# A change to a kernel

A Trainium2 kernel in Tile for eight cores. Each change is traced through the code before it is run; then its result is given, and at the end why.

## The inputs

From the reference program:

~~~python
kernel_name = 'mk_seq_postln_d1_jaxref_r8_d1ba2f'
_drawn_inputs = setup_float32
def setup_float32(seed: int=0):
    np.random.seed(seed)
    _w = jnp.asarray
    def _L0_attn_setup():
        import jax, jax.numpy as jnp
        import numpy as np
        HIDDEN = 512
        NUM_HEADS = 32
        HEAD_DIM = HIDDEN // NUM_HEADS
        def _fp8_roundtrip(x):
            return x.astype(jnp.float8_e4m3fn).astype(jnp.float32)
        key = jax.random.key(0)
        ks = jax.random.split(key, 10)
        B, S = (2, 512)
        hidden_states = jax.random.normal(ks[0], (B, S, HIDDEN), dtype=jnp.float32)
        scale = 0.02
        def lin(kw, kb):
            w = jax.random.normal(kw, (HIDDEN, HIDDEN), dtype=jnp.float32) * scale
            b = jax.random.normal(kb, (HIDDEN,), dtype=jnp.float32) * scale
            return (w, b)
        wq, bq = lin(ks[1], ks[2])
        wk, bk = lin(ks[3], ks[4])
        wv, bv = lin(ks[5], ks[6])
        wl, bl = lin(ks[7], ks[8])
        wq, bq = (_fp8_roundtrip(wq), _fp8_roundtrip(bq))
        wk, bk = (_fp8_roundtrip(wk), _fp8_roundtrip(bk))
        wv, bv = (_fp8_roundtrip(wv), _fp8_roundtrip(bv))
        return {'hidden_states': hidden_states, 'wq': wq, 'bq': bq, 'wk': wk, 'bk': bk, 'wv': wv, 'bv': bv, 'wl': wl, 'bl': bl}
    _L0_attn_in = _L0_attn_setup()
    def _L0_ffn_setup():
        import jax, jax.numpy as jnp
        import numpy as np
        import math
        B, S, IN, OUT = (4, 256, 512, 512)
        E, R, K = (8, 64, 128)
        SCALE = 64.0 / 64.0
        MULTIPLIER = 1.0
        key = jax.random.key(0)
        ks = jax.random.split(key, 6)
        return {'x': jax.random.normal(ks[0], (B, S, IN), jnp.float32), 'W_org': jax.random.normal(ks[1], (OUT, IN), jnp.float32) * 0.02, 'lora_down': jax.random.normal(ks[2], (E, IN, R), jnp.float32) * 0.02, 'lora_up': jax.random.normal(ks[3], (E, R, OUT), jnp.float32) * 0.02, 'lora_keys': jax.random.normal(ks[4], (E, K), jnp.float32), 'Wq': jax.random.normal(ks[5], (K, IN), jnp.float32) * 0.02}
    _L0_ffn_in = _L0_ffn_setup()
    _d = {'L0_attn_hidden_states': _L0_attn_in['hidden_states'], 'L0_attn_wq': _L0_attn_in['wq'], 'L0_attn_bq': _L0_attn_in['bq'], 'L0_attn_wk': _L0_attn_in['wk'], 'L0_attn_bk': _L0_attn_in['bk'], 'L0_attn_wv': _L0_attn_in['wv'], 'L0_attn_bv': _L0_attn_in['bv'], 'L0_attn_wl': _L0_attn_in['wl'], 'L0_attn_bl': _L0_attn_in['bl'], 'L0_ffn_W_org': _L0_ffn_in['W_org'], 'L0_ffn_lora_down': _L0_ffn_in['lora_down'], 'L0_ffn_lora_up': _L0_ffn_in['lora_up'], 'L0_ffn_lora_keys': _L0_ffn_in['lora_keys'], 'L0_ffn_Wq': _L0_ffn_in['Wq']}
    _x0 = _d['L0_attn_hidden_states']
    _d['L0_attn_hidden_states'] = jax.random.normal(jax.random.fold_in(jax.random.key(0), 1), (4, 256, 512), dtype=_x0.dtype)
    del _x0
    return _d
def setup_float32(seed=0):
    import zlib
    import numpy as np
    out = dict(_drawn_inputs(seed))
    spreads = {}
    factors = {'L0_attn_wq': 3.133,
     'L0_attn_bq': 8.0,
     'L0_attn_wk': 2.825,
     'L0_attn_bk': 8.0,
     'L0_attn_bv': 8.0,
     'L0_ffn_lora_keys': 8.0,
     'L0_ffn_Wq': 8.0}
    for name, (base, spread) in spreads.items():
        noise = np.random.default_rng([zlib.crc32(name.encode()), seed]).standard_normal(out[name].shape)
        drawn = base * np.exp(spread * noise) if base else spread * noise
        out[name] = jnp.asarray(drawn.astype(out[name].dtype))
    for name, factor in factors.items():
        out[name] = (out[name] * factor).astype(out[name].dtype)
    return out
def setup_inputs():
    return {k: jnp.asarray(v).astype(jnp.bfloat16) for k, v in setup_float32(0).items()}
~~~

## The kernel

This version passes the check below.

~~~python
from contextlib import ExitStack
from itertools import product
import concourse.bass as bass
import concourse.tile as tile
from concourse import mybir
from concourse.libnrt import get_dma_mask_from_physical, logical_to_physical_core_id
from concourse.masks import make_identity
BF = mybir.dt.bfloat16
F32 = mybir.dt.float32
ACT = mybir.ActivationFunctionType
ALU = mybir.AluOpType
AX = mybir.AxisListType
ET = mybir.EngineType
MESH = ("core_a", "core_b")
EPS = 1e-5
def input_shard_spec():
    return {"L0_attn_hidden_states": (MESH, "hbm", None)}
def _route(arm, rank):
    node = arm.logical - arm.logical % 8 + rank
    phys = logical_to_physical_core_id(node)
    return phys % 8, arm.pa.rid, get_dma_mask_from_physical(arm.pa.phys, phys)
def kernel(tc: tile.TileContext, ins: dict, outs: list) -> None:
    nc = tc.nc
    x_d = ins["L0_attn_hidden_states"][:].flatten_outer_dims()
    w_d = ins["L0_attn_wq"][:].rearrange("(p c) i -> p c i", c=4)
    wo_d = ins["L0_ffn_W_org"][:]
    down_d = ins["L0_ffn_lora_down"][:]
    up_d = ins["L0_ffn_lora_up"][:]
    keys_d = ins["L0_ffn_lora_keys"][:]
    fq_d = ins["L0_ffn_Wq"][:]
    out_d = outs[0][:].flatten_outer_dims()
    with tc.sbuf_pool(name="sb", bufs=1) as sb, tc.psum_pool(name="ps", bufs=1) as psp:
        keep = [psp.tile([128, 512], F32, name="bank%d" % b) for b in range(4)]
        early = tc.psum_pool(name="early", bufs=1)
        pool = early.__enter__()
        bank = [pool.tile([128, 512], F32, name="early%d" % b)[:] for b in range(4)]
        bank += [b[:] for b in keep]
        half = [b.bitcast(BF) for b in bank]
        recv = sb.tile([128, 8], F32, name="recv")
        gath = [sb.tile([128, 512], BF, name="gath%d" % r) for r in range(8)]
        mine = sb.tile([128, 512], BF, name="mine")
        coll = tc.collective(
            replica_groups=[list(range(8))],
            shared_outs=[recv[:]] + [g[:] for g in gath[1:]],
            sems=8,
        )
        order = tc.manual_schedule(engines={ET.PE, ET.Activation, ET.DVE, ET.SP, ET.Pool})
        with order, ExitStack() as stack:
            x = sb.tile([128, 512], BF, name="x")
            w0 = sb.tile([128, 4, 512], BF, name="w0")
            wt = {j: sb.tile([128, 4, 512], BF, name="wt%d" % j) for j in (1, 2)}
            wz = sb.tile([128, 512], BF, name="wz")
            nc.vector.memset(wz[:], 0.0)
            bias = [sb.tile([128, 512], BF, name="bias%d" % j) for j in range(3)]
            for j in range(3):
                nc.vector.memset(bias[j][:], 0.0)
            center = sb.tile([128, 128], BF, name="center")
            nc.vector.memset(center[:], -1.0 / 512.0)
            ident = sb.tile([128, 128], BF, name="ident")
            make_identity(nc, ident[:])
            nc.sync.dma_start(out=x[:], in_=x_d)
            for c in (slice(0, 1), slice(1, 2), slice(2, 4)):
                nc.sync.dma_start(out=w0[:, c], in_=w_d[:, c])
            nc.scalar.preload_act_table_set("natural_log_exp_and_others")
            for j, c in enumerate("qkv"):
                nc.gpsimd.dma_start(out=bias[j][0:1, :], in_=ins["L0_attn_b" + c][:].unsqueeze(0))
            fq = sb.tile([128, 512], BF, name="fq")
            keys = sb.tile([8, 128], BF, name="keys")
            wo = sb.tile([128, 4, 512], BF, name="wo")
            down = sb.tile([128, 8, 4, 64], BF, name="down")
            up = sb.tile([128, 4, 512], BF, name="up")
            for j, c in ((1, "k"), (2, "v")):
                nc.sync.dma_start_transpose(out=wt[j][:], in_=ins["L0_attn_w" + c][:])
            for c in range(4):
                nc.sync.dma_start(out=wo[:, c], in_=wo_d[c * 128 : c * 128 + 128])
            nc.sync.dma_start(out=fq[:], in_=fq_d)
            nc.sync.dma_start(out=keys[:], in_=keys_d)
            for e in (slice(0, 4), slice(4, 8)):
                nc.sync.dma_start(
                    out=down[:, e].rearrange("p e c r -> p e (c r)"),
                    in_=down_d[e].rearrange("e (p c) r -> p e (c r)", c=4),
                )
            for c in (slice(0, 2), slice(2, 4)):
                nc.sync.dma_start(
                    out=up[:, c],
                    in_=up_d.rearrange("e r o -> (e r) o").rearrange("(c p) o -> p c o", p=128)[:, c],
                )
            eps = sb.tile([128, 1], F32, name="eps")
            nc.vector.memset(eps[:], EPS)
            V = sb.tile([128, 32, 17], BF, name="V")
            nc.vector.memset(V[:, :, 16:17], 1.0)
            pmask = sb.tile([128, 2], F32, name="pmask")
            nc.vector.tensor_reduce(
                out=pmask[:],
                in_=ident[:].rearrange("p (a par d) -> p par a d", par=2, d=16),
                axis=AX.XY,
                op=ALU.add,
            )
            def vcopy(out, in_):
                nc.vector.tensor_copy(out=out, in_=in_)
            def acopy(out, in_):
                nc.scalar.copy(out=out, in_=in_)
            def busy(b, n, cols=512):
                for _ in range(n):
                    nc.tensor.matmul(
                        bank[b][:, 0:cols], lhsT=wz[:, 0:128], rhs=wz[:, 0:cols],
                        start=True, stop=True,
                    )
            PS = {(0, 0): 4, (0, 1): 5, (1, 0): 6, (1, 1): 7, (2, 0): 0, (2, 1): 1}
            TB = {(0, 0): 0, (0, 1): 2, (1, 0): 0, (1, 1): 2, (2, 0): 0, (2, 1): 2}
            ps = {
                key: bank[b][:, 0:256].rearrange("p (c n) -> p c n", c=2) for key, b in PS.items()
            }
            def bias_mm(j, hf, start):
                nc.tensor.matmul(
                    ps[j, hf],
                    lhsT=ident[:, 0:1].to_broadcast([128, 128]),
                    rhs=bias[j][:].rearrange("p (q c) -> p c q", c=4)[:, hf * 2 : hf * 2 + 2],
                    start=start,
                    stop=not start,
                )
            busy(7, 32, 64)
            xT = sb.tile([128, 4, 128], BF, name="xT")
            xTj = sb.tile([128, 4, 128], BF, name="xTj")
            hx = [half[b][:, 0:512].rearrange("p (c n) -> p c n", c=4) for b in range(8)]
            for ic in range(4):
                nc.tensor.transpose(
                    hx[4 + ic // 2][:, ic % 2, :], x[:, ic * 128 : (ic + 1) * 128], ident[:]
                )
            vcopy(xT[:, 0:2], hx[4][:, 0:2])
            acopy(xT[:, 2:4], hx[5][:, 0:2])
            for ic in range(4):
                nc.gpsimd.tensor_copy(
                    out=xTj[:, ic].rearrange("p (j tb r) -> p j tb r", j=4, tb=4),
                    in_=xT[:, ic].rearrange("p (tb j r) -> p j tb r", tb=4, j=4),
                )
            wT = {}
            def trans_w(j, hf):
                for g in range(8):
                        k, ic = (g // 4, g % 4) if hf == 0 else (g % 2, g // 2)
                        hb = half[TB[j, hf] + ic // 2].rearrange("p (i k m) -> p i k m", i=4, k=2)
                        nc.tensor.transpose(
                            hb[:, ic % 2, k, :],
                            w0[:, hf * 2 + k, ic * 128 : (ic + 1) * 128],
                            ident[:],
                        )
                wT[j, hf] = sb.tile([128, 4, 2, 128], BF, name="wT%d%d" % (j, hf))
            def evac_w(j, hf, part, eng=None):
                b = TB[j, hf] + part
                (eng or (vcopy, acopy)[part])(
                    wT[j, hf][:, part * 2 : part * 2 + 2].rearrange("p i k m -> p (i k m)"),
                    half[b][:, 0:512],
                )
            hd = [sb.tile([128, 32, 16], BF, name="hd%d" % j) for j in range(2)]
            def proj_mm(j, hf, first=False, last=True, ics=range(4)):
                for ic in ics:
                    nc.tensor.matmul(
                        ps[j, hf],
                        lhsT=(xTj if j == 2 else xT)[:, ic, :],
                        rhs=wT[j, hf][:, ic] if j == 0 else wt[j][:, ic].rearrange(
                            "p (q c) -> p c q", c=4
                        )[:, hf * 2 : hf * 2 + 2],
                        start=first and ic == 0,
                        stop=last and ic == 3,
                    )
            def proj_hd(j, hf):
                if j < 2:
                    out = hd[j][:, :, hf * 8 : hf * 8 + 8].rearrange("p t (c q) -> p c q t", c=2)
                else:
                    out = V[:, :, 0:16].rearrange("p t (q c) -> p c q t", c=4)
                    out = out[:, hf * 2 : hf * 2 + 2]
                high = half[PS[j, hf]][:, 1:512:2]
                nc.vector.transpose(
                    out=out, in_=high.rearrange("p (c h q) -> p c q h", c=2, q=4)
                )
            def dT(j, jj, b, k):
                nc.tensor.transpose(
                    hx[b][:, k, :],
                    hd[j][:, jj * 8 : jj * 8 + 8, :].rearrange("p t d -> p (t d)"),
                    ident[:],
                )
            trans_w(0, 0)
            evac_w(0, 0, 0)
            evac_w(0, 0, 1)
            busy(7, 1, 256)
            busy(7, 1, 64)
            trans_w(0, 1)
            evac_w(0, 1, 0, acopy)
            evac_w(0, 1, 1, vcopy)
            proj_mm(0, 0, first=True, last=False)
            bias_mm(0, 0, False)
            proj_hd(0, 0)
            proj_mm(0, 1, first=True, last=False)
            bias_mm(0, 1, False)
            proj_hd(0, 1)
            bias_mm(1, 0, True)
            proj_mm(1, 0)
            proj_hd(1, 0)
            bias_mm(1, 1, True)
            proj_mm(1, 1)
            proj_hd(1, 1)
            qs = sb.tile([128, 4, 4, 2, 32], BF, name="qs")
            hq = [hx[4 + g][:, 0:2].rearrange("p j (tb h) -> p j tb h", tb=4) for g in range(2)]
            for jj in range(4):
                dT(0, jj, 4 + jj // 2, jj % 2)
            for e in range(2):
                nc.vector.tensor_scalar(
                    out=qs[:, 0:2, :, e], in0=hq[0], scalar1=pmask[:, e : e + 1], scalar2=None,
                    op0=ALU.mult,
                )
                nc.scalar.activation(
                    qs[:, 2:4, :, e], hq[1], ACT.Copy, scale=pmask[:, e : e + 1]
                )
            ks = sb.tile([128, 4, 128], BF, name="ks")
            bias_mm(2, 0, True)
            for jj in range(4):
                dT(1, jj, 6 + jj // 2, jj % 2)
            vcopy(ks[:, 0:2], hx[6][:, 0:2])
            acopy(ks[:, 2:4], hx[7][:, 0:2])
            proj_mm(2, 0)
            proj_hd(2, 0)
            S = [bank[4 + rg] for rg in range(4)]
            for rg2, j, tb, rg1 in product(range(2), range(4), range(4), range(2)):
                rg = rg2 * 2 + rg1
                p, c = tb % 2 * 64, tb // 2 * 128 + j * 32
                nc.tensor.matmul(
                    S[rg][p : p + 64, c : c + 32],
                    lhsT=qs[rg * 32 : rg * 32 + 32, j, tb],
                    rhs=ks[rg * 32 : rg * 32 + 32, j, tb * 32 : tb * 32 + 32],
                    start=j == 0 and tb < 2,
                    stop=False,
                    skip_group_check=True,
                )
            nm = sb.tile([128, 4, 8], BF, name="nm")
            P = [sb.tile([128, 2, 128], BF, name="P%d" % rg) for rg in range(4)]
            PT = sb.tile([128, 4, 2, 128], BF, name="PT")
            def neg_max(rg):
                nc.vector.tensor_reduce(
                    out=nm[:, rg, :],
                    in_=S[rg][:, 0:256].rearrange("p (s t) -> p s t", t=32),
                    axis=AX.X,
                    op=ALU.max,
                    negate=True,
                )
            def sub_max(rg, act=True):
                nc.tensor.matmul(
                    S[rg][:, 0:256],
                    lhsT=ident[:],
                    rhs=nm[:, rg, :].unsqueeze(2).to_broadcast([128, 8, 32]),
                    start=False,
                    stop=True,
                    skip_group_check=True,
                )
                if act:
                    exp_p(rg)
            def exp_p(rg):
                nc.scalar.activation(
                    P[rg][:].rearrange("p b m -> p (b m)"), S[rg][:, 0:256], ACT.Exp, scale=0.25
                )
            def trans_p(rg):
                for e in range(2):
                    nc.tensor.transpose(hx[4 + rg][:, e, :], P[rg][:, e, :], ident[:])
            def context(rg):
                for e in range(2):
                    for tb in range(4):
                        for j in range(4):
                            a = rg * 2 + e
                            nc.tensor.matmul(
                                O[tb * 32 : tb * 32 + 32, j, a * 64 : a * 64 + 17],
                                lhsT=PT[j * 32 : j * 32 + 32, rg, tb // 2].rearrange(
                                    "p (g h) -> p g h", g=4
                                )[:, tb % 2 * 2 + e],
                                rhs=V[j * 32 : j * 32 + 32, tb * 8 + a, :],
                                start=True,
                                stop=True,
                            )
            bias_mm(2, 1, True)
            proj_mm(2, 1, ics=range(2))
            for rg in range(4):
                neg_max(rg)
                sub_max(rg)
                if rg < 2:
                    proj_mm(2, 1, ics=(rg + 2,))
            trans_p(0)
            trans_p(1)
            proj_hd(2, 1)
            early.__exit__(None, None, None)
            mid = tc.psum_pool(name="mid", bufs=1)
            O = mid.__enter__().tile([128, 4, 512], F32, name="O")
            vcopy(PT[:, 0], hx[4][:, 0:2])
            trans_p(2)
            vcopy(PT[:, 1], hx[5][:, 0:2])
            acopy(PT[:, 2], hx[6][:, 0:2])
            trans_p(3)
            vcopy(PT[:, 3], hx[7][:, 0:2])
            for rg in range(4):
                context(rg)
            cc = stack.enter_context(coll)
            sem_x, sem_g = cc.sems[0], cc.sems
            kps = bank[4][:, 256:272]
            for k in range(4):
                nc.tensor.matmul(
                    kps[:, k * 4 : k * 4 + 4],
                    lhsT=keys[:],
                    rhs=ident[0:8, (k // 2 + k) % 2 : 8 : 2],
                    start=True,
                    stop=True,
                )
            keysT = sb.tile([128, 2, 2, 4], BF, name="keysT")
            nc.scalar.activation(
                keysT[:].rearrange("p k m c -> p (k m c)"), kps, ACT.Copy,
                scale=128.0**-0.5 / 256.0,
            )
            xv = x[:].rearrange("p (h d) -> p h d", d=16)
            dh = [slice(0, 8), slice(8, 16)]
            Y = [keep[2 + hf][:, 0:256].rearrange("p (h d) -> p h d", d=8) for hf in range(2)]
            def trans_wo(c, b):
                for oc in range(4):
                    nc.tensor.transpose(hx[b][:, oc, :], wo[:, oc, c::4], ident[:])
            def evac_wo(c, b):
                acopy(woT[:, c], half[b][:, 0:512])
            for hf in range(2):
                nc.tensor.matmul(
                    Y[hf], lhsT=ident[:], rhs=xv[:, :, dh[hf]], start=True, stop=False
                )
            gps = keep[1][:, 320:384].rearrange("p (c e) -> p c e", c=4)
            gT = sb.tile([128, 4, 16], BF, name="gT")
            for c in range(4):
                nc.tensor.matmul(
                    gps[:, c, :],
                    lhsT=fq[:, c::4],
                    rhs=keysT[:].rearrange("p k m c -> p (k m c)"),
                    start=True,
                    stop=True,
                )
            acopy(gT[:], gps)
            woT = sb.tile([128, 4, 512], BF, name="woT")
            for c in range(2):
                trans_wo(c, 4 + c)
                evac_wo(c, 4 + c)
            high = O[:].rearrange("p j (a d) -> p (j a) d", d=64).bitcast(BF)[:, :, 1:34:2]
            raw = sb.tile([128, 17, 32], BF, name="raw")
            rinv = sb.tile([128, 32], BF, name="rinv")
            for ds in (slice(16, 17), slice(0, 8), slice(8, 16)):
                nc.vector.transpose(out=raw[:, ds], in_=high[:, :, ds].rearrange("p a d -> p d a"))
                if ds.start == 0:
                    with nc.allow_low_precision(reason="the context is rounded to bfloat16"):
                        nc.vector.reciprocal(rinv[:], raw[:, 16])
            mid.__exit__(None, None, None)
            ctx = sb.tile([128, 32, 16], BF, name="ctx")
            late = tc.psum_pool(name="late", bufs=1)
            pool = late.__enter__()
            bank = [pool.tile([128, 512], F32, name="late%d" % b)[:] for b in range(4)]
            bank += [b[:] for b in keep]
            half = [b.bitcast(BF) for b in bank]
            hx = [h[:, 0:512].rearrange("p (c n) -> p c n", c=4) for h in half]
            gcp = bank[1][:, 320:384].rearrange("p (c e) -> p c e", c=4)
            gc = sb.tile([128, 4, 16], BF, name="gc")
            st = sb.tile([128, 2, 6], F32, name="sta")
            YT = [bank[2 + q][:, 0:256].rearrange("p (c n) -> p c n", c=2) for q in range(2)]
            for c in range(4):
                nc.tensor.matmul(
                    YT[c // 2][:, c % 2], lhsT=x[:, c::4], rhs=ident[:], start=c % 2 == 0, stop=False,
                    skip_group_check=True,
                )
            for hf in range(2):
                ds = dh[hf]
                nc.vector.tensor_tensor(
                    out=ctx[:, :, ds].rearrange("p h d -> p d h"),
                    in0=raw[:, ds],
                    in1=rinv[:].unsqueeze(1).to_broadcast([128, 8, 32]),
                    op=ALU.mult,
                )
                nc.tensor.matmul(
                    Y[hf], lhsT=ident[:], rhs=ctx[:, :, ds], start=False, stop=True
                )
                if hf == 0:
                    nc.tensor.matmul(gcp, lhsT=ident[:], rhs=gT[:], start=True, stop=False)
                    for c in range(4):
                        nc.tensor.matmul(
                            gcp,
                            lhsT=center[:],
                            rhs=gT[:, c : c + 1, :].to_broadcast([128, 4, 16]),
                            start=False,
                            stop=c == 3,
                        )
                    acopy(gc[:], gcp)
            for c in range(4):
                nc.tensor.matmul(
                    YT[c // 2][:, c % 2], lhsT=ctx[:].rearrange("p h d -> p (h d)")[:, c::4], rhs=ident[:],
                    start=False, stop=True, skip_group_check=True,
                )
            yT = sb.tile([128, 4, 128], BF, name="yT")
            for q in range(2):
                acopy(yT[:, q * 2 : q * 2 + 2], YT[q])
            trans_wo(2, 0)
            trans_wo(3, 1)
            for hf in range(2):
                nc.vector.bn_stats(out=st[:, hf, :], in_=keep[2 + hf][:, 0:256])
            mv = sb.tile([128, 2], F32, name="mva")
            nc.vector.bn_aggr(out=mv[:], in_=st[:])
            lv = sb.tile([128, 2], F32, name="lv")
            r = sb.tile([128, 1], BF, name="r")
            negm = sb.tile([128, 1], BF, name="negm")
            nc.scalar.activation(lv[:, 0:1], mv[:, 1:2], ACT.Ln, bias=eps[:])
            nc.scalar.activation(r[:], lv[:, 0:1], ACT.Exp, scale=-0.5)
            nc.vector.tensor_scalar(
                out=negm[:], in0=mv[:, 0:1], scalar1=-1.0, scalar2=None, op0=ALU.mult
            )
            yg = bank[0][:, 256:272]
            ygs = sb.tile([128, 16], BF, name="ygs")
            sc = bank[1][:, 256:272]
            part = sb.tile([128, 8], F32, name="part")
            def center_y(q):
                nc.tensor.matmul(
                    YT[q],
                    lhsT=negm[:].to_broadcast([128, 128]),
                    rhs=ident[:].unsqueeze(1).to_broadcast([128, 2, 128]),
                    start=False,
                    stop=True,
                    skip_group_check=True,
                )
            center_y(0)
            for c in range(4):
                nc.tensor.matmul(yg, lhsT=yT[:, c], rhs=gc[:, c], start=c == 0, stop=c == 3)
            center_y(1)
            vcopy(ygs[:], yg)
            ycT = sb.tile([128, 4, 128], BF, name="ycT")
            for q in range(2):
                acopy(ycT[:, q * 2 : q * 2 + 2], YT[q])
            nc.tensor.matmul(
                sc, lhsT=r[:].to_broadcast([128, 128]), rhs=ygs[:], start=True, stop=True
            )
            vcopy(part[0:64, :], sc[0:64, 0:8])
            vcopy(part[64:128, :], sc[64:128, 8:16])
            eps2 = sb.tile([128, 1], F32, name="eps2")
            nc.vector.tensor_scalar(
                out=eps2[:], in0=mv[:, 1:2], scalar1=EPS, scalar2=EPS, op0=ALU.add, op1=ALU.mult
            )
            for c in (2, 3):
                for q in range(2):
                    cols = slice(q * 256, q * 256 + 256)
                    vcopy(woT[:, c, cols], half[c - 2][:, cols])
            n_x = None
            for arm in tc.SwitchCoreId([ET.Pool], n=128):
                pid, rid, mask = _route(arm, (arm.logical % 8) ^ 1)
                mask &= -mask
                n_x = bin(mask).count("1")
                cc.remote_dma(
                    recv[:], part[:], remote_sem=sem_x, pid=pid, routing_id=rid, dma_engine_mask=mask
                )
            cc.wait_inc(sem_x, n_x, acquire=[recv[:]])
            tot = sb.tile([128, 8], F32, name="tot")
            gm = sb.tile([128, 1], F32, name="gm")
            nc.vector.tensor_tensor_reduce(
                out=tot[:], in0=part[:], in1=recv[:], scale=-1.0, scalar=3.0e38,
                op0=ALU.add, op1=ALU.min, accum_out=gm[:],
            )
            ge = sb.tile([128, 8], F32, name="ge")
            gs = sb.tile([128, 1], F32, name="gs")
            h = sb.tile([128, 512], BF, name="h")
            for hf, b in enumerate((2, 3)):
                for ic in range(4):
                    nc.tensor.matmul(
                        bank[b][:, 0:256].rearrange("p (e r) -> p e r", e=4),
                        lhsT=ycT[:, ic, :],
                        rhs=down[:, hf * 4 : hf * 4 + 4, ic, :],
                        start=ic == 0,
                        stop=ic == 3,
                    )
                if hf:
                    nc.scalar.activation(
                        ge[:], tot[:], ACT.Exp, bias=gm[:], scale=-1.0, accum_out=gs[:]
                    )
                (acopy, vcopy)[hf](h[:, hf * 256 : hf * 256 + 256], bank[b][:, 0:256])
            hb = [hx[b][:, 0, :] for b in (4, 5, 0, 1)]
            def base_mm(ic, hf):
                nc.tensor.matmul(
                    Y[hf],
                    lhsT=ycT[:, ic, :],
                    rhs=woT[:, ic].rearrange("p (h d) -> p h d", d=16)[:, :, dh[hf]],
                    start=False,
                    stop=False,
                    skip_group_check=True,
                )
            def trans_h(c):
                nc.tensor.transpose(hb[c], h[:, c * 128 : c * 128 + 128], ident[:])
            base_mm(0, 0)
            trans_h(0)
            trans_h(1)
            base_mm(0, 1)
            base_mm(1, 0)
            base_mm(1, 1)
            trans_h(2)
            trans_h(3)
            base_mm(2, 0)
            base_mm(3, 0)
            base_mm(2, 1)
            base_mm(3, 1)
            cf = sb.tile([128, 4], F32, name="cf")
            nc.vector.reciprocal(gs[:], gs[:])
            nc.scalar.activation(cf[:], ge[:, 0:4], ACT.Copy, scale=gs[:])
            hT = [sb.tile([128, 128], BF, name="hT%d" % c) for c in range(4)]
            for c in (0, 2):
                nc.vector.tensor_scalar(
                    out=hT[c][:],
                    in0=hb[c],
                    scalar1=ge[:, c : c + 1],
                    scalar2=gs[:],
                    op0=ALU.mult,
                    op1=ALU.mult,
                )
                nc.scalar.activation(
                    hT[c + 1][:], hb[c + 1], ACT.Copy, scale=cf[:, c + 1 : c + 2]
                )
            st2 = sb.tile([128, 2, 6], F32, name="stb")
            def up_mm(c, hf):
                nc.tensor.matmul(
                    Y[hf],
                    lhsT=hT[c][:],
                    rhs=up[:, c].rearrange("p (h d) -> p h d", d=16)[:, :, dh[hf]],
                    start=False,
                    stop=c == 3,
                    skip_group_check=True,
                )
            for c, hf in ((0, 0), (0, 1), (1, 0), (2, 0), (3, 0), (1, 1), (2, 1), (3, 1)):
                up_mm(c, hf)
            ubf = sb.tile([128, 32, 16], BF, name="ubf")
            for hf in range(2):
                nc.vector.bn_stats(out=st2[:, hf, :], in_=keep[2 + hf][:, 0:256])
            acopy(ubf[:, :, dh[0]], Y[0])
            mv2 = sb.tile([128, 2], F32, name="mvb")
            nc.vector.bn_aggr(out=mv2[:], in_=st2[:])
            r2 = sb.tile([128, 1], F32, name="r2")
            vcopy(ubf[:, :, dh[1]], Y[1])
            nc.scalar.activation(lv[:, 1:2], mv2[:, 1:2], ACT.Ln, bias=eps2[:])
            nc.scalar.activation(r2[:], lv[:, 1:2], ACT.Exp, scale=-0.5)
            nc.vector.tensor_scalar(
                out=mine[:],
                in0=ubf[:].rearrange("p h d -> p (h d)"),
                scalar1=mv2[:, 0:1],
                scalar2=r2[:],
                op0=ALU.subtract,
                op1=ALU.mult,
            )
            for arm in tc.SwitchCoreId([ET.Pool, ET.SP, ET.Activation], n=128):
                rk = arm.logical % 8
                if rk:
                    if rk % 2 == 0:
                        nc.gpsimd.tensor_copy(out=mine[0:1, 0:1], in_=mine[0:1, 0:1])
                    pid, rid, mask = _route(arm, 0)
                    cc.remote_dma(
                        gath[rk][:], mine[:], remote_sem=sem_g[rk], pid=pid, routing_id=rid,
                        dma_engine_mask=mask,
                    )
                else:
                    nc.sync.dma_start(out=out_d[0:128, :], in_=mine[:])
                    for k, s in enumerate((1, 3, 5, 4, 7, 2, 6)):
                        src = logical_to_physical_core_id(arm.logical + s)
                        n = bin(get_dma_mask_from_physical(src, arm.pa.phys)).count("1")
                        cc.wait_inc(sem_g[s], n, acquire=[gath[s][:]])
                        q = nc.scalar if k in (1, 3) else nc.sync
                        q.dma_start(out=out_d[s * 128 : (s + 1) * 128, :], in_=gath[s][:])
            late.__exit__(None, None, None)
~~~

## The check

Each version is built for the chip and then run in the instruction-level simulator with its race detector on. The run must end, and the outputs must be finite and agree with the reference within bounds. A version can fail by a data race, a semaphore race, a deadlock, NaN or inf, wrong values, a read of memory that it has not written, or a refusal by the build. The simulator fills memory that was never written with NaN and refuses most reads of bytes that still belong to an earlier tile. Tile gives a tile its slot at its first write; tiles of one tag take their slots in the order in which the code first writes them, while other ready work may be reordered; a deadlock over slots is found when the kernel is built.

## Change 1, to the kernel above

~~~diff
--- before.py
+++ after.py
@@ -366,7 +366,7 @@
             for hf in range(2):
                 ds = dh[hf]
                 nc.vector.tensor_tensor(
-                    out=ctx[:, :, ds].rearrange("p h d -> p d h"),
+                    out=ctx[:].rearrange("p h d -> p (h d)")[:, hf * 256 : hf * 256 + 256].rearrange("p (d h) -> p d h", d=8),
                     in0=raw[:, ds],
                     in1=rinv[:].unsqueeze(1).to_broadcast([128, 8, 32]),
                     op=ALU.mult,
~~~

### Trace

1. The only hunk changes the `out=` operand of the `tensor_tensor` that writes `ctx` inside `for hf in range(2)`. Before: `ctx[:, :, ds].rearrange("p h d -> p d h")`, shape [128, 8, 32], element steps 1 for d and 16 for h. After: columns hf*256 to hf*256+255 of the flat 512, viewed as (d h) with d=8, so shape [128, 8, 32], steps 32 for d and 1 for h. Tile `ctx` is [128, 32, 16] BF, 512 elements per partition. No PSUM bank, semaphore or tag is touched.

2. Is the operand legal? The flat view is contiguous, the slice has 256 = 8*32 elements, and `in0=raw[:, ds]` is [128, 8, 32], as is `in1`. Output is SBUF bfloat16, partitions from dim 0. Shapes match, so the build has nothing new to object to in this operand. The unit step on the output only helps speed.

3. Which element lands where? Old: value (d, h) with d = hf*8 + dd goes to flat position h*16 + d. New: it goes to hf*256 + dd*32 + h = d*32 + h. First trip hf=0: dd=0, h=1 moves from position 16 to position 1. Middle: hf=0, dd=7, h=31 moves from 503 to 255. Last: hf=1, dd=7, h=31 stays at 511. The storage order is now d-major, while the tile is still declared [128, 32, 16] h-major.

4. Which reads follow? First, inside the loop: `nc.tensor.matmul(Y[hf], lhsT=ident[:], rhs=ctx[:, :, ds], start=False, stop=True)`. With hf=0, `ctx[:, :, 0:8]` reads positions h*16 + 0..7 for h = 0..31, that is 0..7, 16..23, up to 496..503. Trip 0 has written only positions 0..255. Positions 256 and above (h = 16..31) are written by trip 1, which comes later in program order.

5. Does anything else write `ctx` before that matmul? `ctx = sb.tile([128, 32, 16], BF, name="ctx")` is allocated with no memset, in pool `sb` with bufs=1, and its name occurs only in this write and in the reads by Y and by YT. In the passing version trip 0 wrote exactly `ctx[:, :, 0:8]`, the set read by its matmul, so every byte was covered. Now positions 256..263, 272..279 up to 496..503 are unwritten at the first Y matmul: 16 runs of 8, 128 of the 256 columns read.

6. Could the order be otherwise, so that trip 1's write precedes the read? The kernel runs under `tc.manual_schedule` naming PE and DVE, so each engine's stream is as written, and dependencies come from the access history in program order. The read of trip 0 is traced before trip 1's write, so the later write is, if it overlaps, held behind the read as a write after read. The read therefore sees unwritten bytes on every schedule.

7. What does the read meet? The simulator fills never-written memory with NaN. `sb` holds its tiles with bufs=1 under distinct names, and the listing shows no release of an `sb` tile before `ctx` that would put earlier finite data there. The question is whether the NaN is carried on or the read itself is refused. The check lists a read of memory not written as a failure of its own, and a NaN in the matmul's rhs would spread through `Y[0]`: a product with identity sums over all 128 partitions, and 0 times NaN is NaN. Both describe the same event; the read is the earlier point.

8. Later reads, briefly. At hf=1 all 512 positions are written, so `ctx[:, :, 8:16]` reads finite but permuted values: position h*16 + d holds the value of head (h*16+d) % 32 and dim (h*16+d) // 32. The YT matmuls take `[:, c::4]` from the same permuted flat view, so attention output would be added to `x` with mixed features. Wrong values would follow even had the coverage been complete; `Y[0]` reaches `bn_stats` and the result through `mv`.

9. Ranking: the read of unwritten columns at the hf=0 matmul is certain and comes first; NaN in `Y[0]` follows from it, and the permutation is last. Races are excluded by the tracked dependencies on `ctx`. The forecast is that the run stops, or goes bad, at the first Y matmul reading `ctx` beyond column 255: an uninitialised read, with NaN as the form it would take if the read were let through.

Verdict before the run: it reads memory that it has not written, or goes out of bounds (chance of passing: 2 in 100).

### Result

The version read memory that it had not written, or went out of bounds.

~~~text
concourse.bass_interp.WorkerFailure: Worker process crashed during simulation: 1 (exit code 1), 2 (exit code 1), 3 (exit code 1), 4 (exit code 1), 5 (exit code 1), 6 (exit code 1), 7 (exit code 1), 8 (exit code 1)
Worker 1 raised RuntimeError: Attempt to read data for sbuf tensor ctx_557 (id: 52) accessed memory that's partially uninitialized
(The other workers' errors are in this exception's `raised`, and on stderr.)
~~~

## Trying a fix

Steps 4 and 5 found this fault: worker 1's "partially uninitialized" read of `ctx_557` is the hf=0 `Y` matmul. This repair supplies d-major addressing, `d*32 + h`, to the declaration and both readers, because step 8's permutation would otherwise remain in `Y` and `YT`.

~~~diff
--- before.py
+++ after.py
@@ -348,5 +348,5 @@
                         nc.vector.reciprocal(rinv[:], raw[:, 16])
             mid.__exit__(None, None, None)
-            ctx = sb.tile([128, 32, 16], BF, name="ctx")
+            ctx = sb.tile([128, 16, 32], BF, name="ctx")
             late = tc.psum_pool(name="late", bufs=1)
             pool = late.__enter__()
@@ -373,5 +373,5 @@
                 )
                 nc.tensor.matmul(
-                    Y[hf], lhsT=ident[:], rhs=ctx[:, :, ds], start=False, stop=True
+                    Y[hf], lhsT=ident[:], rhs=ctx[:, ds].rearrange("p d h -> p h d"), start=False, stop=True
                 )
                 if hf == 0:
@@ -388,5 +388,5 @@
             for c in range(4):
                 nc.tensor.matmul(
-                    YT[c // 2][:, c % 2], lhsT=ctx[:].rearrange("p h d -> p (h d)")[:, c::4], rhs=ident[:],
+                    YT[c // 2][:, c % 2], lhsT=ctx[:].rearrange("p (q c) h -> p c h q", c=4)[:, c], rhs=ident[:],
                     start=False, stop=True, skip_group_check=True,
                 )
~~~

At hf=0 the write covers d=0..7, exactly what the `Y` matmul reads. For `YT`, column h*4+q takes d=q*4+c, the old feature h*16+q*4+c, so the values match. Tile size and accumulation flags stay the same. The new risk is the stationary operand: 128 columns as 32 by 4, steps 1 and 128, which do not merge. `qs` already gives a stationary operand two free dimensions, though contiguous ones, so a refusal is possible but less likely. Chance of passing: 83 in 100.

The patched version was refused by the build.

~~~text
AssertionError: matmul: the stationary operand (lhsT) lowers to [[512, 128], [1, 32], [128, 4]], which must be a [K, M] pattern with exactly one free dimension (got 3 dims including the partition dim); slice or rearrange lhsT so its free dims merge (the compiler back end: "RHS AP can only have one free dimension")
~~~

### A second try, on top of the first

The build refused the first patch before simulation, so that patch fell short in its `YT` operand; whether the uninitialised read is gone is not yet shown. The message's `[[512, 128], [1, 32], [128, 4]]` has 128 partitions with row step 512, then 32 heads at step 1 and four q values at step 128. Merging them would need the outer step to equal the inner count times the inner step: 4*128 = 512, not 1. In d-major storage the `c::4` feature order is therefore never one free dimension. Reordering those columns would also break the pairing with `x`, `gT`, `down` and `woT`. This repair gives `YT` an h-major source. A tile `ctxh`, copied after both multiplies, supplies `c::4` with a single step of 4. The d-major `ctx` stays as the multiply's output and feeds `Y`.

~~~diff
--- before.py
+++ after.py
@@ -386,7 +386,9 @@
                         )
                     acopy(gc[:], gcp)
+            ctxh = sb.tile([128, 32, 16], BF, name="ctxh")
+            vcopy(ctxh[:].rearrange("p h d -> p d h"), ctx[:])
             for c in range(4):
                 nc.tensor.matmul(
-                    YT[c // 2][:, c % 2], lhsT=ctx[:].rearrange("p (q c) h -> p c h q", c=4)[:, c], rhs=ident[:],
+                    YT[c // 2][:, c % 2], lhsT=ctxh[:].rearrange("p h d -> p (h d)")[:, c::4], rhs=ident[:],
                     start=False, stop=True, skip_group_check=True,
                 )
~~~

`YT` regains the operand form that the first version built with. The copy reads 16 by 32 elements and writes all 512 positions of `ctxh`, after both multiplies on DVE and before the `YT` matmuls, which depend on it. It moves bfloat16 values unchanged. It costs 1 KiB more per partition, a small addition to the listed tiles. The strided moving operand of `Y` was traced before the refusal without complaint, so a later objection to it is the main remaining risk. Chance of passing: 93 in 100.

The patched version passed the check.

The run confirms the layout in the simulator; it was not run on a chip. The patch cures the fault: `Y` reads the positions its trip writes, and `YT` reads the old feature order. The change keeps its unit-step multiply output, but the write at step 16 returns in the `ctxh` copy. `YT` now waits for that copy, which takes one more DVE instruction and 1 KiB per partition. The code shows no other reader of `ctx` to mend.

## Why change 1 failed

The first rule comes from the check and the first message: most reads of bytes never written are refused, this one among them. The message names the tensor but not the instruction; by the code, the `Y[0]` matmul is the only reader of `ctx` before trip 1's write completes the coverage. Before the change, each trip wrote exactly the `ctx[:, :, ds]` that its matmul read, and one flat h-major order served both readers.

The second rule comes from the build's assertion: outside `perf_mode=DoubleRow`, a stationary operand must lower to the partitions and one free dimension. The h-major `[:, c::4]` met it with a single step of 4, while the same features in d-major storage need two steps that do not merge. The `qs` operand named in the first try is no precedent: its two dimensions are contiguous and merge into one of 64 elements at step 1. The moving operand of `Y` is not under that rule and can read the d-major tile directly.

A chip would be harmed by the unrepaired change too, by the code alone (not run): the first matmul would add leftover bytes into `Y[0]`, and later reads would take d-major features as if h-major.

The trace in hindsight. The forecast was right. Step 4 decided it, by comparing the columns trip 0 writes with those its matmul reads; step 5 supported it by finding no other writer of `ctx`. Recounted, the moves of step 3 and the 16 runs of 8 hold.

Step 7 left open whether a NaN would travel on or the read be refused; the message settles it as a refused read. Step 8's permutation never showed in a run, because the read came first. Both patches addressed it, and the first one met the build's limit on `lhsT`.

To carry over. When a change re-lays out a tile written in pieces inside a loop, list the flat positions that each read takes and those that have been written by then; matching shapes do not show that they are the same bytes. Then check that each later reader can decode the new element order, and that, outside `perf_mode=DoubleRow`, the free dimensions of a stationary operand still merge into one.
